# A change to a kernel

A Trainium2 kernel in raw Bass. Each change is traced through the code before it is run; then its result is given, and at the end why.

## The inputs

From the reference program:

~~~python
kernel_name = 'mk_gnn_ffn_d4_gnn_r8_c44b4f'
~~~

The reference program's inputs, by name, type and shape:

~~~text
x: float32 [1250, 512]
src: int32 [40000]
dst: int32 [40000]
edge_weight: float32 [40000]
L0_gnn_Wl0: float32 [512, 512]
L0_gnn_bl0: float32 [512]
L0_gnn_Wr0: float32 [512, 512]
L0_gnn_Wl1: float32 [512, 512]
L0_gnn_bl1: float32 [512]
L0_gnn_Wr1: float32 [512, 512]
L0_ffn_ln1_g: float32 [512]
L0_ffn_ln1_b: float32 [512]
L0_ffn_wq: float32 [512, 512]
L0_ffn_wk: float32 [512, 512]
L0_ffn_wv: float32 [512, 512]
L0_ffn_wo: float32 [512, 512]
L0_ffn_ln2_g: float32 [512]
L0_ffn_ln2_b: float32 [512]
L0_ffn_wr: float32 [512, 64]
L0_ffn_w1: float32 [64, 512, 256]
L0_ffn_b1: float32 [64, 256]
L0_ffn_w2: float32 [64, 256, 512]
L0_ffn_b2: float32 [64, 512]
L1_gnn_weight: float32 [512, 512]
L1_gnn_bias: float32 [512]
L1_ffn_gfc1_w: float32 [512, 512]
L1_ffn_gfc1_b: float32 [512]
L1_ffn_gfc2_w: float32 [8, 512]
L1_ffn_gfc2_b: float32 [8]
L1_ffn_W1: float32 [256, 512]
L1_ffn_b1: float32 [256]
L1_ffn_W2: float32 [512, 256]
L1_ffn_b2: float32 [512]
L1_ffn_ln_g: float32 [512]
L1_ffn_ln_b: float32 [512]
L1_ffn_tv_W1: float32 [8, 256, 512]
L1_ffn_tv_b1: float32 [8, 256]
L1_ffn_tv_W2: float32 [8, 512, 256]
L1_ffn_tv_b2: float32 [8, 512]
L1_ffn_tv_ln_g: float32 [8, 512]
L1_ffn_tv_ln_b: float32 [8, 512]
L2_gnn_W: float32 [3, 512, 512]
L2_gnn_b: float32 [3, 512]
L2_gnn_gamma: float32 [3, 512]
L2_gnn_beta: float32 [3, 512]
L2_ffn_Wr: float32 [512, 8]
L2_ffn_br: float32 [8]
L2_ffn_W1: float32 [8, 512, 512]
L2_ffn_b1: float32 [8, 512]
L2_ffn_W2: float32 [8, 512, 512]
L2_ffn_b2: float32 [8, 512]
L3_gnn_W: float32 [512, 512]
L3_gnn_b: float32 [512]
L3_ffn_ln1_g: float32 [512]
L3_ffn_ln1_b: float32 [512]
L3_ffn_ln2_g: float32 [512]
L3_ffn_ln2_b: float32 [512]
L3_ffn_wq: float32 [512, 512]
L3_ffn_bq: float32 [512]
L3_ffn_wk: float32 [512, 512]
L3_ffn_bk: float32 [512]
L3_ffn_wv: float32 [512, 512]
L3_ffn_bv: float32 [512]
L3_ffn_wo: float32 [512, 512]
L3_ffn_bo: float32 [512]
L3_ffn_router_w: float32 [512, 8]
L3_ffn_router_b: float32 [8]
L3_ffn_w1: float32 [8, 512, 256]
L3_ffn_b1: float32 [8, 256]
L3_ffn_w2: float32 [8, 256, 512]
L3_ffn_b2: float32 [8, 512]
~~~

## The kernel

This version passes the check below. Parts that the changes do not touch are left out, as marked.

~~~python
import concourse.bass as bass
from concourse import mybir
from contextlib import ExitStack, contextmanager
import numpy as np
N = 1250
D = 512
E = 40000
P = 125
T = N // P
C = D // 128
ET = E // P
RUN = 4
# ... lines 13 to 16 left out
CH = [(0, 500), (500, 500), (1000, 250)]
# ... lines 18 to 27 left out
    def __init__(self, eng, sem, base=0):
        self.eng, self.sem, self.base, self.n = eng, sem, base, 0
# ... lines 30 to 35 left out
def build_graph(nc, k, CT, WT, src_pt, dst_pt, w_pt, dst_rows, scr_minmax, scr_tab, beside):
    SLOTS = 8
    with ExitStack() as ctx:
        def sb(name, shape, dt=fp32):
            return ctx.enter_context(nc.sbuf_tensor(name, shape, dt))
        def sem(name):
            return ctx.enter_context(k.semaphore(nc, name))
# ... lines 43 to 62 left out
        ps = k.ps
# ... lines 64 to 66 left out
        with nc.Block() as block:
# ... lines 68 to 95 left out
            def _(v):
# ... lines 97 to 127 left out
                s.did(v.scalar_tensor_tensor(ov[:, 2, :], ov[:, 1, :], -1000.0, iot[:, :], ALU.mult, ALU.add))
                s.did(v.scalar_tensor_tensor(ov[:, 0, :], iot[:, :], 1.0, ov[:, 1, :], ALU.add, ALU.mult))
# ... lines 130 to 133 left out
                s.did(v.tensor_scalar(tl[:, 4:5], tl[:, 2:3], 1000.0, float(ET - 1), ALU.add, ALU.min))
# ... lines 135 to 137 left out
                s.did(v.tensor_scalar(ti[:, 0:1], tl[:, 5:6], 1.0, float(RUN - 2), ALU.max, ALU.add))
# ... lines 139 to 144 left out
                v.tensor_scalar(tl[:, 6:7], tf[:, 1:2], float(RUN), 1.0, ALU.mult, ALU.add).then_inc(lens_ready, 1)
# ... lines 146 to 158 left out
        def window(eng, w):
            entry = eng.snap(eng.value_load(tab[0:1, bass.ds(w * 4 + 3, 1)], min_val=0, max_val=2 ** 31 - 1))
# ... lines 161 to 166 left out
        with nc.Block() as block:
            @block.sync
            def _(sp):
                beside(sp)
            @block.vector
            def _(v):
                def onehots(tile, nth, base):
                    slot = bass.ds(nth % SLOTS, 1)
# ... lines 175 to 177 left out
                    v.tensor_scalar(ohs[:, slot, :].rearrange("p o n -> p (o n)"), io16[:, 0:N], sF[:, bass.ds(tile, 1)], None, ALU.is_equal)
                    v.scalar_tensor_tensor(
                        ohd[:, slot, :].rearrange("p o (a b) -> p (o a) b", a=4),
                        io16[:, bass.ds(base, WIN)].unsqueeze(1).broadcast_to([P, 4, WIN]),
                        dF[:, bass.ds(tile, 1)],
                        wp[:, bass.ds(tile, 1), :].rearrange("p o f -> p (o f)").unsqueeze(2).broadcast_to([P, 4, WIN]),
                        ALU.is_equal, ALU.mult).then_inc(onehots_ready, 1)
                with v.Fori(0, T) as i:
                    for j in range(WPT):
# ... lines 187 to 189 left out
                        with v.Fori(0, runs) as q:
# ... lines 191 to 193 left out
            def _(pe):
                pe.sem_inc(onehots_used, SLOTS)
                def add_tile(half, nth, start):
                    slot = bass.ds(nth % SLOTS, 1)
                    pe.wait_ge(onehots_ready, nth + 1)
                    for c, (c0, cn) in enumerate(CH):
# ... lines 200 to 213 left out
                with pe.Fori(0, T) as i:
                    for j in range(WPT):
# ... lines 216 to 219 left out
                        with pe.Fori(0, runs) as q:
# ... lines 221 to 227 left out
            def _(act):
# ... lines 229 to 236 left out
                def parts_to_columns(i, j):
                    act.wait_ge(parts_added, i * WPT + j + 1)
                    n = min(WIN, P - j * WIN)
                    for b, (s0, sn) in enumerate(SPLIT):
                        for half, mat in enumerate((CT, WT)):
                            act.activation(mat[:, s0:s0 + sn, bass.ds(i * P + j * WIN, n)],
                                           ps[0:P, 6 + b, 0:64 * sn].rearrange("p (s n) -> p s n", n=64)
                                           [:, :, WIN * half:WIN * half + n], ACT.Copy).then_inc(parts_out, 1)
                with act.Fori(0, T) as i:
# ... lines 246 to 250 left out
class Kit:
# ... lines 252 to 261 left out
    def semaphore(self, nc, name):
        with nc.semaphore(name) as s:
            yield s
        self.used_semaphores.append(s)
    def clear_semaphores(self, nc):
        todo, self.used_semaphores = self.used_semaphores, []
        with nc.Block() as block:
            @block.gpsimd
# ... lines 270 to 281 stand in the diff
def in_two(dst, src):
    return [(dst[0:120], src[0:120]), (dst[120:P], src[120:P])]
def norm_rows(nc, k, x, xn, xT=None, affine=None, eps=1e-5, beside=(), have_stats=False, later=()):
    with ExitStack() as ctx:
        def sb(name, shape, dt=fp32):
            return ctx.enter_context(nc.sbuf_tensor(k.name(name), shape, dt))
        def sem(name):
            return ctx.enter_context(k.semaphore(nc, k.name(name)))
        st = k.stats
        mv = sb("mean_var", [P, T, 2])
        sd = sb("std", [P, T])
        rs = sb("rstd", [P, T])
        stats, var_ready, std_ready, inv_ready = sem("stats"), sem("var_ready"), sem("std_ready"), sem("inv_ready")
# ... lines 295 to 301 stand in the diff
                    for i in range(T):
                        v.bn_stats(st[:, i, :], x[:, i, :]).then_inc(stats, 1)
                    v.wait_ge(stats, T)
                for i in range(T):
                    v.bn_aggr(mv[:, i, :], st[:, i, :]).then_inc(stats, 1)
                v.wait_ge(stats, T if have_stats else 2 * T)
                v.tensor_scalar(sd[:, :], mv[:, :, 1], eps, None, ALU.add).then_inc(var_ready, 1)
                v.wait_ge(std_ready, 1)
                v.reciprocal(rs[:, :], sd[:, :]).then_inc(inv_ready, 1)
                v.wait_ge(inv_ready, 1)
                for i in range(T):
                    v.tensor_scalar(xn[:, i, :], x[:, i, :], mv[:, i, 0:1], rs[:, i:i + 1], ALU.subtract, ALU.mult)\
# ... lines 314 to 319 stand in the diff
                    copy_transposed(act, k, xT, transposed, copied, affine)
            if xT is not None:
                @block.tensor
                def _(pe):
                    transpose_rows(pe, k, xn, transposed, copied, rows_ready)
def transpose_rows(pe, k, xn, transposed, copied, rows_ready=None):
    g = 0
    for c0, cn in CH:
# ... lines 328 to 337 left out
def copy_transposed(act, k, xT, transposed, copied, affine=None):
    g = 0
    for c0, cn in CH:
        for c in range(C):
# ... lines 342 to 344 left out
            else:
                act.activation(xT[:, c, c0:c0 + cn], k.ps[:, g % 8, 0:cn], ACT.Identity,
                               bias=affine[1][:, c:c + 1], scale=affine[0][:, c:c + 1]).then_inc(copied, 1)
            g += 1
def transpose_only(nc, k, xn, xT, beside=()):
    with k.semaphore(nc, k.name("loaded")) as loaded, k.semaphore(nc, k.name("transposed")) as transposed, \
            k.semaphore(nc, k.name("copied")) as copied:
        with nc.Block() as block:
            loads_beside(block, loaded, beside)
# ... lines 354 to 359 left out
def load(nc, k, pairs):
    with k.semaphore(nc, k.name("loaded")) as loaded:
        with nc.Block() as block:
            @block.sync
            def _(sp):
                for dst, src in pairs:
                    sp.dma_start(dst, src).then_inc(loaded, 16)
                sp.wait_ge(loaded, 16 * len(pairs))
def stats_behind(v, k, x, i, done):
    if i:
        v.wait_ge(done, i)
        v.bn_stats(k.stats[:, i - 1, :], x[:, i - 1, :])
def rows_product(nc, k, terms, bias, finish, stats_of=None, biased=None):
    (engine, take), = finish.items()
    with k.semaphore(nc, k.name("summed")) as summed, k.semaphore(nc, k.name("taken")) as taken, \
            k.semaphore(nc, k.name("bias_added")) as bias_added:
        with nc.Block() as block:
# ... lines 377 to 385 left out
            def takes(eng):
                for i in range(T):
                    eng.wait_ge(summed, i + 1)
                    psum = k.ps[0:P, i % 8, :]
                    if bias is not None:
                        eng.tensor_tensor(biased[:, i % 2, :], psum, bias[:, :], ALU.add).then_inc(bias_added, 1)
# ... lines 392 to 402 left out
def columns_product(nc, k, terms, mchunks, take, reuse=None, beside=(), vector=None):
    with k.semaphore(nc, k.name("summed")) as summed, k.semaphore(nc, k.name("taken")) as taken, \
            k.semaphore(nc, k.name("loaded")) as loaded:
        with nc.Block() as block:
            loads_beside(block, loaded, beside)
            @block.tensor
            def _(pe):
                g = 0
                for m in range(mchunks):
                    for c0, cn in CH:
# ... lines 413 to 425 left out
            def _(act):
                g = 0
                for m in range(mchunks):
                    for n, (c0, cn) in enumerate(CH):
# ... lines 430 to 436 left out
def add_rows(out, base=None):
    return {"vector": lambda v, i, psum: v.tensor_tensor(out[:, i, :], (out if base is None else base)[:, i, :],
                                                         psum, ALU.add)}
def split(nc, k, pairs):
    with k.semaphore(nc, k.name("hi")) as hi_done:
        with nc.Block() as block:
            @block.scalar
            def _(act):
                for x, hi, lo in pairs:
# ... lines 446 to 448 left out
            def _(v):
                n = 0
                for x, hi, lo in pairs:
# ... lines 452 to 460 left out
def linear_split(nc, k, lhsT, w, bias, y, matrix=None, beside=()):
    with ExitStack() as ctx:
        def sem(name):
            return ctx.enter_context(k.semaphore(nc, k.name(name)))
        summed, y_hi, taken, loaded = sem("summed"), sem("y_hi"), sem("taken"), sem("loaded")
        g_hi, slab_used, bias_added = sem("g_hi"), sem("slab_used"), sem("bias_added")
        def full(i):
            return k.ps[0:P, i % 8, :] if bias is None else bias[1][:, i % 2, :]
# ... lines 469 to 472 left out
        with nc.Block() as block:
            @block.sync
            def _(sp):
# ... lines 476 to 482 left out
                for dst, src in beside:
                    sp.dma_start(dst, src).then_inc(loaded, 16)
                if beside:
                    sp.wait_ge(loaded, 16 * len(beside))
# ... lines 487 to 496 left out
            def _(act):
                for i in range(T):
# ... lines 499 to 501 left out
                    act.wait_ge(summed if bias is None else bias_added, i + 1)
                    act.activation(y[0][:, i, :], full(i), ACT.Copy).then_inc(y_hi, 1)
            @block.vector
            def _(v):
                for i in range(T):
# ... lines 507 to 510 left out
                    if bias is not None:
                        v.wait_ge(summed, i + 1)
                        v.tensor_tensor(full(i), k.ps[0:P, i % 8, :], bias[0][:, :], ALU.add).then_inc(bias_added, 1)
# ... lines 514 to 516 left out
def values(nc, k, x1, wraw, braw, V):
    with ExitStack() as ctx:
# ... lines 519 to 521 left out
        terms, parts = three_terms(x1, wp, C), [(wraw, *wp)]
# ... lines 523 to 534 left out
def attention(nc, k, x1, w_qk, b_qk, Vall, ctxT, room, spare, spare_free, late_loads, sums_dram):
    H, DH = 8, 64
    HALF = 5
    SCALE = DH ** -0.5
    with ExitStack() as ctx:
        def sb(name, shape, dt=fp32):
            return ctx.enter_context(nc.sbuf_tensor(k.name(name), shape, dt))
        def sem(name):
            return ctx.enter_context(k.semaphore(nc, k.name(name)))
        def pair(name, shape):
            return sb(name + "_hi", shape, f32r), sb(name + "_lo", shape, f32r)
        wraw = room(128, (C, 128))
        wph, wpl = pair("w", [128, C, 128])
        bias = b_qk is not None
        bcol = sb("b_cols", [128, 2])
        LOADS = 32 if bias else 16
        Q1, Q2 = sb("Q_hi_twice", [128, 2, N], f32r), sb("Q_lo_max", [DH + 1, 2, N], f32r)
        K1, K2 = sb("K_hi_lo", [128, 2, N], f32r), sb("K_hi_one", [DH + 1, 2, N], f32r)
# ... lines 553 to 558 left out
        INV = ((0, 600, room(DH, (600,))), (600, N - 600, sb("inv", [DH, N - 600])[:, :]))
        mx, mr, negm = sb("mx", [P, T, 3]), sb("mr", [P, T]), sb("negm", [P, T + 1], f32r)
        w_in, w_hi, w_split, ones_set = sem("w_in"), sem("w_hi"), sem("w_split"), sem("ones_set")
        proj_done, v_in, s_done, row_done = sem("proj_done"), sem("v_in"), sem("s_done"), sem("row_done")
        st_done, pv_done, qk_hi, row_hi = (sem(n) for n in ("st_done", "pv_done", "qk_hi", "row_hi"))
# ... lines 564 to 569 stand in the diff
        ROW = (SQ, SQ + 1, ST + 2)
        def three(pe, out, l, r, start, stop):
            pe.matmul(out, l[0], r[0], start=start, stop=False)
            pe.matmul(out, l[0], r[1], start=False, stop=False)
            return pe.matmul(out, l[1], r[0], start=False, stop=stop)
        def schedule(eng, tiles, between):
            first, second = range(HALF), range(HALF, T)
            tiles(0, 0, first, True, True)
            with eng.Fori(0, H // 2 - 1) as i:
                for j in range(2):
                    tiles(i * 2 + j, j, second, True, True)
                    between(i * 2 + j, j, bass.ds(i, 1), True, True)
                    tiles(i * 2 + (j + 1), 1 - j, first, True, True)
            tiles(H - 2, 0, second, True, False)
            between(H - 2, 0, slice(H // 2 - 1, H // 2), True, False)
            tiles(H - 1, 1, first, False, False)
            tiles(H - 1, 1, second, False, False)
            between(H - 1, 1, slice(H // 2 - 1, H // 2), False, False)
        with nc.Block() as block:
            @block.sync
# ... lines 590 to 599 stand in the diff
                    sp.wait_ge(sums_in, h * 32 + 16)
                    sp.dma_start(sums[:, 0, :], sums_dram[0, :].rearrange("(p q) -> p q", p=P)).then_inc(sums_in, 16)
                    sp.wait_ge(inv_ready, h + 1)
                    sp.dma_start(sums_dram[1, :].rearrange("(p q) -> p q", p=P), sums[:, 1, :]).then_inc(inv_in, 16)
# ... lines 604 to 619 stand in the diff
            def _(pe):
                pe.sem_inc(pv_done, 1)
                pe.sem_inc(lo_done, 2)
                pe.wait_ge(ones_set, 5)
                def project(h, between=lambda: None, row=None):
                    pe.wait_ge(w_split, h + 2)
                    for n, (c0, cn) in enumerate(CH):
                        if row is not None and ST + n == ROW[2]:
                            pe.wait_ge(row_hi, row)
                        o = ps[:, ST + n, 0:cn]
# ... lines 630 to 632 left out
                            if c == C - 1:
                                mm.then_inc(proj_done, 1)
                            between()
                def score(h, j, cc):
# ... lines 637 to 642 stand in the diff
                    c0, cn = CH[n]
                    if t >= 1:
                        pe.wait_ge(p_out, h * 30 + (3 * t + n - 2))
                    o = ps[0:P, ST + n, 0:cn]
                    pe.matmul(o, K1[:, j, P * t:P * t + P], Q1[:, j, c0:c0 + cn], start=True, stop=False)
                    pe.matmul(o, K2[:, j, P * t:P * t + P], Q2[:, j, c0:c0 + cn], start=False, stop=True)\
                        .then_inc(st_done, 1)
                def times_v(h, t, n):
                    c0, cn = CH[n]
# ... lines 652 to 657 left out
                def rest_times_v(h, t):
                    pe.wait_ge(p_lo, h * T + (t + 3))
                    for n, (c0, cn) in enumerate(CH):
# ... lines 661 to 663 left out
                def minus_max(h):
                    pe.wait_ge(negm_ready, h + 1)
                    for n, (c0, cn) in enumerate(CH):
                        for t in range(c0 // P, (c0 + cn) // P):
                            o = (P + 1) * (t - c0 // P)
                            mm = pe.matmul(ps[0:1, ROW[n], o:o + P + 1], negm[:, t:t + 1],
                                           eye[:, :], start=True, stop=True, skip_group_check=True)
                        mm.then_inc(row_done, 1)
                def tiles(h, j, those, has_next, has_second):
# ... lines 673 to 682 stand in the diff
                        if t == 1:
                            pe.wait_ge(ctx_out, h * 3 + 1)
                            pe.wait_ge(v_in, h * 2 + 2)
                        for n in range(3):
                            if t:
                                times_v(h, t - 1, n)
                            if has_next and n == 0:
# ... lines 690 to 692 left out
                def between(h, j, chunk, has_next, has_second):
# ... lines 694 to 696 left out
                    if has_next:
                        pe.wait_ge(p_out, h * 30 + 30)
                        minus_max(h + 1)
                    rest_times_v(h, T - 1)
# ... lines 701 to 716 stand in the diff
            def _(act):
                act.sem_inc(ctx_out, 1)
                def split_hi(h, through):
                    if through is not None:
                        act.wait_ge(proj_done, through)
                    act.wait_ge(w_in, h * LOADS + LOADS)
                    act.activation(wph[:, :, :], wraw[:, :, :], ACT.Copy).then_inc(w_hi, 1)
                def rounded(out, psum, b):
                    if bias:
                        return act.activation(out, psum, ACT.Identity, bias=b)
                    return act.activation(out, psum, ACT.Copy)
                def take_projections(h, j):
                    bq, bk = bcol[0:DH, j:j + 1], bcol[DH:128, j:j + 1]
                    for n, (c0, cn) in enumerate(CH):
# ... lines 731 to 737 stand in the diff
                        m = cn // P
                        act.activation(Q2[DH:DH + 1, j, c0:c0 + cn].rearrange("p (m q) -> p m q", m=m),
                                       ps[0:1, ROW[n], 0:m * (P + 1)].rearrange("p (m q) -> p m q", m=m)[:, :, 0:P],
                                       ACT.Copy).then_inc(row_hi, 1)
                def tiles(h, j, those, has_next, has_second):
                    for t in those:
                        act.wait_ge(pv_done, h * T + (max(t - 1, 0) + 1))
                        act.wait_ge(p_lo, h * T + (t + 1))
                        for n, (c0, cn) in enumerate(CH):
                            act.wait_ge(st_done, h * 30 + (3 * t + n + 1))
                            act.activation(PH[:, t % 2, c0:c0 + cn], ps[0:P, ST + n, 0:cn], ACT.Exp,
                                           scale=SCALE).then_inc(p_hi, 1)
                            act.activation(PT[:, t % 2, c0:c0 + cn], ps[0:P, ST + n, 0:cn], ACT.Exp,
# ... lines 751 to 753 left out
                def between(h, j, chunk, has_next, has_second):
                    act.wait_ge(norm_out, h * 2 + 2)
                    act.wait_ge(lo_done, h * T + (T + 2))
                    for n, (c0, cn) in enumerate(CH):
                        act.activation(cu[:, c0:c0 + cn], ps[:, ACC + n, 0:cn], ACT.Copy).then_inc(ctx_out, 1)
                    if has_next:
# ... lines 760 to 769 left out
            def _(pool):
                pool.sem_inc(norm_out, 2)
                def normalise(h, j, chunk):
                    pool.wait_ge(inv_in, h * 48 + 48)
                    pool.sem_inc(cu_ready, 1)
                    for c0, cn, inv in INV:
                        pool.tensor_tensor(ctxT[DH * j:DH * j + DH, chunk, c0:c0 + cn].rearrange("p o n -> p (o n)"),
                                           cu[0:DH, c0:c0 + cn], inv[:, :], ALU.mult).then_inc(norm_out, 1)
                    pool.wait_ge(norm_out, h * 2 + 4)
                last = []
                def tiles(h, j, those, has_next, has_second):
                    if last and HALF - 1 in those:
                        normalise(*last[0])
                def between(h, j, chunk, has_next, has_second):
# ... lines 784 to 787 left out
            def _(v):
# ... lines 789 to 795 left out
                v.memset(K2[DH:DH + 1, :, :].bitcast(fp32), 1.0).then_inc(ones_set, 1)
                v.memset(negm[:, :].bitcast(fp32), 0.0).then_inc(ones_set, 1)
                v.memset(VH[:, :, DH:128].bitcast(fp32), 1.0).then_inc(ones_set, 1)
                v.memset(VL[:, :, DH:128].bitcast(fp32), 0.0).then_inc(ones_set, 1)
                v.tensor_copy(eye[:, :], k.ident[0:P, 0:P + 1]).then_inc(ones_set, 1)
                def rest(out, psum, hi, b):
                    if bias:
                        return v.scalar_tensor_tensor(out, psum, b, hi, ALU.add, ALU.subtract)
                    return v.tensor_tensor(out, psum, hi, ALU.subtract)
# ... lines 805 to 820 stand in the diff
                        .then_inc(w_split, 1)
                def take_v(h):
                    v.tensor_copy(VH[:, :, 0:DH], Vall[:, :, bass.ds(h * DH, DH)]).then_inc(v_in, 1)
                    v.wait_ge(v_in, h * 2 + 1)
                    v.tensor_tensor(VL[:, :, 0:DH], Vall[:, :, bass.ds(h * DH, DH)], VH[:, :, 0:DH].bitcast(fp32),
                                    ALU.subtract).then_inc(v_in, 1)
                def maxima(h, t):
                    for n, (c0, cn) in enumerate(CH):
                        cc = 3 * t + n
                        v.wait_ge(s_done, h * 30 + (cc + 1))
                        v.tensor_reduce(mx[:, t, n:n + 1], ps[0:P, SQ + cc % 2, 0:cn], AX.X, ALU.max)\
# ... lines 832 to 841 left out
                def tiles(h, j, those, has_next, has_second):
                    for t in those:
                        if has_next:
# ... lines 845 to 851 left out
                def between(h, j, chunk, has_next, has_second):
                    if has_next:
                        negate(h + 1)
                    remainder(h, T - 1)
                    if has_next:
# ... lines 857 to 871 left out
def route(nc, k, yT, wr, br, E_, topk, cap, keep_last, r):
    with ExitStack() as ctx:
        def sb(name, shape, dt=fp32):
            return ctx.enter_context(nc.sbuf_tensor(k.name(name), shape, dt))
        def sem(name):
            return ctx.enter_context(k.semaphore(nc, k.name(name)))
# ... lines 878 to 896 left out
        ps = k.ps
# ... lines 898 to 906 left out
        with nc.Block() as block:
# ... lines 908 to 915 left out
            def _(pe):
# ... lines 917 to 936 left out
                for n, (c0, cn) in enumerate(CH):
# ... lines 938 to 941 left out
            def _(act):
# ... lines 943 to 945 left out
                for n, (c0, cn) in enumerate(CH):
                    act.activation(r.gateT[:, c0:c0 + cn], ps[0:E_, 5 + n, 0:cn], ACT.Copy).then_inc(gT_out, 1)
            @block.vector
            def _(v):
# ... lines 950 to 959 left out
                s.did(v.tensor_reduce(m1[:, :], W[:, :, :], AX.X, ALU.add))
# ... lines 961 to 978 left out
                if topk == 2:
                    v.tensor_tensor(M16[:, :, :], OH[:, 0, :, :], OH[:, 1, :, :], ALU.add).then_inc(masks, 1)
# ... lines 981 to 986 left out
                if cap is None:
# ... lines 988 to 991 left out
                    for b in range(1, N // (2 * P)):
                        s.did(v.scalar_tensor_tensor(blk[:, 0, :], cnt[:, :], float(2 * P * b), blk[:, 0, :],
                                                     ALU.is_gt, ALU.add))
# ... lines 995 to 998 left out
                    for e in range(1, E_):
                        s.did(v.tensor_tensor(blk[:, 2, e:e + 1], blk[:, 2, e - 1:e], blk[:, 0, e - 1:e], ALU.add))
# ... lines 1001 to 1005 left out
                    s.did(v.tensor_tensor(POS[:, :, :], POS[:, :, :],
                                          blk[:, 1, :].unsqueeze(1).broadcast_to([P, T, E_]), ALU.add))
                    s.wait()
                for c in range(topk):
                    s.did(v.tensor_tensor(W[:, :, :], OH[:, c, :, :], POS[:, :, :], ALU.mult))
                    s.wait()
                    s.did(v.tensor_reduce(pk[:, c, :], W[:, :, :], AX.X, ALU.add))
# ... lines 1013 to 1018 left out
                else:
# ... lines 1020 to 1023 left out
                    for c in range(2):
                        s.did(v.scalar_tensor_tensor(tmp[:, 2 + c, :], ix[:, c, :], float(cap), tmp[:, c, :],
                                                     ALU.mult, ALU.add))
# ... lines 1027 to 1034 left out
                    for c in range(2):
                        s.did(v.tensor_tensor(r.put[:, c, :], tmp[:, c, :], spare[:, c, :], ALU.add))
                    s.wait()
                    if keep_last:
# ... lines 1039 to 1044 left out
                        for c in range(2):
                            s.did(v.tensor_scalar(tmp[:, c, :], tmp[:, c, :], -1.0, 1.0, ALU.mult, ALU.add))
                        s.wait()
                    else:
                        s.did(v.tensor_tensor(m1[:, :], top[:, :, 0], top[:, :, 1], ALU.add))
# ... lines 1050 to 1058 left out
                if topk == 2:
# ... lines 1060 to 1062 left out
                    v.tensor_tensor(G[:, :, :], W[:, :, :], PR[:, :, :], ALU.add).then_inc(gates_ready, 1)
# ... lines 1064 to 1066 left out
def experts(nc, k, r, rows_in, E_, F, R, tiles, func, w1, b1, w2, affine, buf, ybuf, dynamic, room=None, residual=None):
    FC = F // 128
    EPG = 2 if tiles == 1 else 1
    RING = 4
    ROUNDS = E_ // (RING * EPG)
    with ExitStack() as ctx:
        def sb(name, shape, dt=fp32):
            return ctx.enter_context(nc.sbuf_tensor(k.name(name), shape, dt))
        def sem(name):
            return ctx.enter_context(k.semaphore(nc, k.name(name)))
# ... lines 1077 to 1088 left out
        w_in, w_used = [sem(f"w_in{g}") for g in range(RING)], [sem(f"w_used{g}") for g in range(RING)]
# ... lines 1090 to 1093 left out
        ps = k.ps
        def group(eng, i, g, body):
            e = i * RING + g
            if dynamic:
                n = eng.snap(eng.value_load(r.tab[0:1, 0, bass.ds(e, 1)], min_val=1, max_val=N // (2 * P)))
                first = eng.snap(eng.value_load(r.tab[0:1, 1, bass.ds(e, 1)], min_val=0, max_val=r.max_blocks))
                with eng.Fori(0, n) as q:
# ... lines 1101 to 1103 left out
        def run(eng, body, after=None):
            with eng.Fori(0, ROUNDS) as i:
# ... lines 1106 to 1109 left out
        def run_ahead(eng, ahead, body, after=None):
# ... lines 1111 to 1124 left out
            with eng.Fori(0, ROUNDS - 1) as i:
# ... lines 1126 to 1129 left out
        def rows_of(u, s):
            return bass.ds(nc.s_assert_within(u * (2 * R) + s * R, 0, r.rows - R,
# ... lines 1132 to 1134 left out
        with nc.Block() as block:
# ... lines 1136 to 1144 left out
            def _(pool):
                for c in range(r.topk):
                    for t in range(T):
                        pool.indirect_dma_start(buf, bass.IndirectOffsetOnAxis(ap=r.put[:, c, t:t + 1], axis=0),
# ... lines 1149 to 1160 left out
            def _(pe):
# ... lines 1162 to 1175 left out
                def products(i, u, g, parity):
                    pe.wait_ge(w_in[g], (i + 1) * (48 * EPG))
# ... lines 1178 to 1196 left out
            def _(act):
                def weights(i, g):
                    act.wait_ge(w_used[g], i + 1)
                    for x_ in range(EPG):
                        e = (i * RING + g) * EPG + x_
                        act.dma_start(w1s[:, g * EPG + x_, :, :], w1[bass.ds(e, 1)].rearrange("o p c f -> p (o c) f"))\
                            .then_inc(w_in[g], 16)
                        act.dma_start(w2s[:, g * EPG + x_, :, :],
                                     w2[bass.ds(e, 1)].rearrange("o (c p) n -> p (o c) n", p=128))\
                            .then_inc(w_in[g], 16)
                        act.dma_start(b1s[:, g * EPG + x_, :], b1[bass.ds(e, 1)].rearrange("o p f -> p (o f)"))\
                            .then_inc(w_in[g], 16)
                def hidden(i, u, g):
                    for s in range(2):
                        act.wait_ge(h_done[s], u + 1)
                        for m in range(FC):
                            act.activation(hT[:, s, m, :], ps[:, 4 * s + 1, R * m:R * m + R], func,
                                           bias=b1s[:, g * EPG + second(s), m:m + 1]).then_inc(h_out[s], 1)
# ... lines 1215 to 1218 left out
                with act.Fori(0, ROUNDS - 1) as i:
# ... lines 1220 to 1226 left out
            def _(v):
                v.sem_inc(y_out[0], 1)
                v.sem_inc(y_out[1], 1)
                if residual is not None:
                    x, res = residual
                    v.tensor_tensor(x[:, :, :], x[:, :, :], res[:, :, :], ALU.add)
                def affine_rows(u, parity, used):
                    for s in range(2):
# ... lines 1235 to 1238 left out
                        else:
                            for c in range(C):
                                last = v.tensor_scalar(xbT[:, s, parity, c, :], ps[:, 4 * s, R * c:R * c + R],
                                                       affine[0][:, c:c + 1], affine[1][:, c:c + 1], ALU.mult,
                                                       ALU.add)
# ... lines 1244 to 1250 left out
def combine(nc, k, r, x, b2, ybuf, E_, out=None):
    with ExitStack() as ctx:
        Y = ctx.enter_context(nc.sbuf_tensor(k.name("Y"), [P, 4, D], fp32))
        got = [k.gpsimd_dma_semaphore(nc, "got") for _ in range(4)]
        used, summed, taken, stored = (ctx.enter_context(k.semaphore(nc, k.name(n)))
                                       for n in ("y_used", "summed", "taken", "stored"))
        K_ = r.topk
        with nc.Block() as block:
# ... lines 1259 to 1266 left out
            def _(pool):
                for n in range(K_ * T):
# ... lines 1269 to 1271 left out
                    pool.indirect_dma_start(Y[:, n % 4, :], None, ybuf,
                                            bass.IndirectOffsetOnAxis(ap=r.get[:, c, t:t + 1], axis=0))\
# ... lines 1274 to 1282 left out
            def _(v):
                for t in range(T):
                    v.wait_ge(summed, t + 1)
                    v.tensor_tensor(x[:, t, :], x[:, t, :], k.ps[0:P, t % 8, :], ALU.add).then_inc(taken, 1)
                    v.wait_ge(taken, t + 1)
                    for c in range(K_):
                        n = t * K_ + c
                        v.wait_ge(got[n % 4], 16 * (n // 4 + 1))
                        v.scalar_tensor_tensor(x[:, t, :], Y[:, n % 4, :], r.gate[:, c, t:t + 1], x[:, t, :],
                                               ALU.mult, ALU.add).then_inc(used, 1)
# ... lines 1293 to 1322 left out
def l0_gnn(nc, k, a, x, matrix):
    with ExitStack() as ctx:
# ... lines 1325 to 1333 left out
        norm_rows(nc, k, x, x, hT, beside=weights(0))
        linear_split(nc, k, hT, wl, None, u, (matrix, G, matrix_slabs(x)))
        rows_product(nc, k, three_terms(G, u, T) + [(hT, wr, C)], bl, relu_rows(x), biased=biased)
        transpose_only(nc, k, x, hT, beside=weights(1))
        linear_split(nc, k, hT, wl, None, u, beside=in_two(x, rowtiles(a["x"])))
# ... lines 1339 to 1341 left out
def add_relu(x):
    return {"vector": lambda v, i, psum: v.scalar_tensor_tensor(x[:, i, :], psum, 0.0, x[:, i, :], ALU.max, ALU.add)}
def transformer(nc, k, a, x128, pre, E_, F, cap, func, keep_last, buf, ybuf, x_spill, sums_dram, out=None):
    with ExitStack() as ctx:
# ... lines 1346 to 1352 left out
        norm_rows(nc, k, x, res, have_stats=True, later=[(to, what, x_out) for to, what in in_two(rowtiles(x_spill), x)],
                  beside=[(g1[:, :], a[pre + "ln1_g_c"]), (b1[:, :], a[pre + "ln1_b_c"]),
                                         (g2[:, :], a[pre + "ln2_g_c"]), (b2[:, :], a[pre + "ln2_b_c"])])
        bias = pre + "bo" in a
        with ExitStack() as c2:
            room = Room(Gf)
            ctxT, Vplace = room(128, (C, N)), room(128, (T, D))
            wv, bv = Vplace[:, 0:C, :], Vplace[0:1, C:C + 1, :] if bias else None
# ... lines 1361 to 1364 left out
            with ExitStack() as c3:
                xn = sb(c3, "xn", [P, T, D])
                norm_rows(nc, k, res, xn, ctxT, (g1, b1),
                          beside=[(wv, kchunks(a[pre + "wv"]))]
                          + ([(bv[:, 0, :], row(a[pre + "bv"]))] if bias else []))
            split(nc, k, [(ctxT, *pair)])
            values(nc, k, pair, wv, bv, Vplace[0:P])
            attention(nc, k, pair, a[pre + "wqk"], a[pre + "bqk"] if bias else None, Vplace[0:P], ctxT, room, spare, x_out,
                      [(wo[:, :, :], kchunks(a[pre + "wo"]))]
                      + ([(bo[:, :], a[pre + "bo"].partition_broadcast(P))] if bias else []), sums_dram)
            rows_product(nc, k, [(ctxT, wo, C)], bo if bias else None, add_rows(res), res, biased)
        yn, xnT = sb(ctx, "yn", [P, T, D]), sb(ctx, "xnT", [128, C, N])
        b2r, wr, br = sb(ctx, "b2r", [E_, D]), sb(ctx, "wr", [128, C, E_]), sb(ctx, "br", [1, E_])
        norm_rows(nc, k, res, yn, xnT, (g2, b2), have_stats=True,
                  beside=in_two(x, rowtiles(x_spill)) + [(b2r[:, :], a[pre + "b2"]), (wr[:, :, :], kchunks(a[pre + ("router_w" if bias else "wr")]))]
                  + ([(br[:, :], row(a[pre + "router_b"]))] if bias else []))
        r = Routing(nc, k, ctx, E_, 2, cap)
        route(nc, k, xnT, wr, br[:, :] if bias else None, E_, 2, cap, keep_last, r)
# ... lines 1383 to 1386 left out
def graph_layer(nc, k, x, w_dram, b_dram, matrix, inner_bias, finish):
    with ExitStack() as ctx:
# ... lines 1389 to 1391 left out
        with nc.sbuf_tensor(k.name("xn"), [P, T, D], fp32) as xn:
            norm_rows(nc, k, x, xn, xT, beside=[(w[:, :, :], kchunks(w_dram)), (b[:, :], b_dram.partition_broadcast(P))])
# ... lines 1394 to 1403 left out
def l2_gnn(nc, k, a, x, matrix):
    with ExitStack() as ctx:
        def sb(name, shape):
            return ctx.enter_context(nc.sbuf_tensor(k.name(name), shape, fp32))
        def sem(name):
            return ctx.enter_context(k.semaphore(nc, k.name(name)))
# ... lines 1410 to 1415 left out
        with nc.sbuf_tensor(k.name("xn"), [P, T, D], fp32) as xn:
            norm_rows(nc, k, x, xn, xT, beside=weights(0) + [(cols[:, :, :, :], a["L2_gnn_bgb"])])
        G, h = pair_of(nc, k, ctx, "G", [P, T, N]), pair_of(nc, k, ctx, "h", [P, T, D])
        slabs = sb("slabs", [P, 2, N])
        for l in range(3):
            steps, var_ready, std_ready, scale_ready = sem("steps"), sem("var"), sem("std"), sem("scale_ready")
            linear_split(nc, k, xT, w, None, h, (matrix, G, slabs) if l == 0 else None)
            columns_product(nc, k, three_terms(h, G, T), C, lambda act, m, ch, n, psum:
                            act.activation(xT[:, m, ch[0]:ch[0] + ch[1]], psum, ACT.Identity,
                                           bias=cols[:, 0, l, m:m + 1]),
                            beside=weights(l + 1) if l < 2 else ())
            with nc.Block() as block:
                @block.vector
                def _(v):
                    s = Steps(v, steps)
                    for m in range(C):
                        for n, (c0, cn) in enumerate(CH):
# ... lines 1433 to 1437 left out
                    v.tensor_scalar(sc[:, :], mv[:, :, 1], 1e-5, None, ALU.add).then_inc(var_ready, 1)
# ... lines 1439 to 1447 left out
                def _(act):
# ... lines 1449 to 1451 left out
                    for m in range(C):
                        act.activation(xT[:, m, :], xT[:, m, :], ACT.Relu, bias=sh[:, m:m + 1],
                                       scale=sc[:, m:m + 1])
        turned, taken = sem("turned"), sem("taken")
        with nc.Block() as block:
# ... lines 1457 to 1466 left out
            def _(v):
                for i in range(T):
                    v.wait_ge(turned, i + 1)
                    v.tensor_tensor(x[:, i, :], x[:, i, :], k.ps[0:P, i % 8, :], ALU.add).then_inc(taken, 1)
                    stats_behind(v, k, x, i, taken)
                stats_behind(v, k, x, T, taken)
def l2_ffn(nc, k, a, x, buf, ybuf):
    E_, F = 8, 512
    with ExitStack() as ctx:
# ... lines 1476 to 1479 left out
        norm_rows(nc, k, x, xn, xT, have_stats=True, beside=[(wr[:, :, :], kchunks(a["L2_ffn_Wr"])), (br[:, :], row(a["L2_ffn_br"])),
# ... lines 1481 to 1485 left out
def l1_ffn(nc, k, a, x):
    E_, F, FC = 8, 256, 2
    with ExitStack() as ctx:
        def sb(c_, name, shape):
            return c_.enter_context(nc.sbuf_tensor(k.name(name), shape, fp32))
        def sem(name):
            return ctx.enter_context(k.semaphore(nc, k.name(name)))
# ... lines 1493 to 1497 left out
        with ExitStack() as c2:
# ... lines 1499 to 1506 left out
            norm_rows(nc, k, x, xn, xT, have_stats=True, beside=[
# ... lines 1508 to 1519 left out
            columns_product(nc, k, [(gw, xT, C)], C, lambda act, m, ch, n, psum:
                            act.activation(gh[:, (3 * m + n) % 4, 0:ch[1]], psum, ACT.Relu, bias=gb[:, m:m + 1],
# ... lines 1522 to 1524 left out
            with nc.Block() as block:
# ... lines 1526 to 1548 left out
                def _(v):
                    s = Steps(v, steps)
                    s.did(v.tensor_reduce(ghm[:, :], ghs[:, :, :], AX.X, ALU.add))
# ... lines 1552 to 1563 left out
                    s.did(v.tensor_tensor(gB[:, :], g2b[:, :], k.ps[:, 0, 0:E_], ALU.add))
                    v.tensor_tensor(gC[:, :], g2c[:, :], k.ps[0:E_, 1, 0:1], ALU.add).then_inc(rows_ready, 1)
# ... lines 1566 to 1570 left out
                    for e in range(E_):
                        if e:
                            v.wait_ge(accs, 2 * e)
                        v.scalar_tensor_tensor(W1f, tv1[:, e, :], gB[:, e:e + 1], W1f, ALU.mult, ALU.add)\
# ... lines 1575 to 1594 left out
def finish_graph(nc, k, CT, WT, W, w_spill, ah_spill, mean_spill):
    with ExitStack() as ctx:
        def sb(name, shape):
            return ctx.enter_context(nc.sbuf_tensor(k.name(name), shape, fp32))
        def sem(name):
            return ctx.enter_context(k.semaphore(nc, k.name(name)))
# ... lines 1601 to 1606 left out
        with nc.Block() as block:
# ... lines 1608 to 1654 left out
            def _(v):
# ... lines 1656 to 1659 left out
                v.tensor_scalar(cols[:, 0, :], k.ps[0:P, 5, 0:T], 1.0, None, ALU.add).then_inc(deg1, 1)
# ... lines 1661 to 1699 left out
def program(nc, a, out):
    k = Kit()
    with ExitStack() as ctx:
        k.lasting = ctx
        k.ps = ctx.enter_context(nc.psum_tensor("ps", [128, 8, 512], fp32))
# ... lines 1705 to 1723 left out
        with ExitStack() as c2:
# ... lines 1725 to 1737 left out
            def beside(sp):
# ... lines 1739 to 1826 left out
~~~

## The check

Each version is built for the chip and then run in the instruction-level simulator with its race detector on. The run must end, and the outputs must be finite and agree with the reference within bounds. A version can fail by a data race, a semaphore race, a deadlock, NaN or inf, wrong values, a read of memory that it has not written, or a refusal by the build. The simulator fills memory that was never written with NaN and refuses most reads of bytes that still belong to an earlier tile.

## Change 1, to the kernel above

~~~diff
--- before.py
+++ after.py
@@ -270,12 +270,10 @@
             def _(pool):
                 for s in todo:
                     pool.sem_clear(s)
-def loads_beside(block, sem, pairs, later=()):
+def loads_beside(block, sem, pairs):
     if pairs:
         @block.sync
         def _(sp):
-            for dst, src, done in later:
-                sp.dma_start(dst, src).then_inc(done, 16)
             for dst, src in pairs:
                 sp.dma_start(dst, src).then_inc(sem, 16)
             sp.wait_ge(sem, 16 * len(pairs))
@@ -295,7 +293,7 @@
         rows_ready, transposed, copied = sem("rows_ready"), sem("transposed"), sem("copied")
         loaded = sem("loaded")
         with nc.Block() as block:
-            loads_beside(block, loaded, beside, later)
+            loads_beside(block, loaded, beside)
             @block.vector
             def _(v):
                 if not have_stats:
@@ -314,6 +312,8 @@
                         .then_inc(rows_ready, 1)
             @block.scalar
             def _(act):
+                for dst, src, done in later:
+                    act.dma_start(dst, src).then_inc(done, 16)
                 act.wait_ge(var_ready, 1)
                 act.activation(sd[:, :], sd[:, :], ACT.Sqrt).then_inc(std_ready, 1)
                 if xT is not None:
@@ -564,6 +564,7 @@
         s_out, p_out, qk_lo, ctx_out = (sem(n) for n in ("s_out", "p_out", "qk_lo", "ctx_out"))
         negm_ready, inv_ready, norm_out = (sem(n) for n in ("negm_ready", "inv_ready", "norm_out"))
         sums_in, inv_in, late_in, cu_ready = (sem(n) for n in ("sums_in", "inv_in", "late_in", "cu_ready"))
+        q_up, k_in = sem("q_up"), sem("k_in")
         max_steps, p_hi, p_lo, lo_done = sem("max_steps"), sem("p_hi"), sem("p_lo"), sem("lo_done")
         ps = k.ps
         ACC, ST, SQ = 0, 3, 6
@@ -590,10 +591,10 @@
             def _(sp):
                 def load_weights(h, wait):
                     sp.wait_ge(w_split, wait)
-                    sp.dma_start(wraw[:, :, :], w_qk[bass.ds(h, 1)].rearrange("o p c n -> p (o c) n"))\
+                    sp.dma_start(wraw[:, :, :], w_qk[h])\
                         .then_inc(w_in, 16)
                     if bias:
-                        sp.dma_start(bcol[:, bass.ds(h % 2, 1)], b_qk[bass.ds(h, 1)].rearrange("o p n -> p (o n)")).then_inc(w_in, 16)
+                        sp.dma_start(bcol[:, h % 2:h % 2 + 1], b_qk[h]).then_inc(w_in, 16)
                 def turn_sums(h):
                     sp.wait_ge(ctx_out, h * 3 + 4)
                     sp.dma_start(sums_dram[0:1, :], cu[DH:DH + 1, :]).then_inc(sums_in, 16)
@@ -604,16 +605,23 @@
                     sp.wait_ge(inv_in, h * 48 + 16)
                     for c0, cn, inv in INV:
                         sp.dma_start(inv[:, :], sums_dram[1, c0:c0 + cn].partition_broadcast(DH)).then_inc(inv_in, 16)
+                def copy_keys(h, j):
+                    sp.wait_ge(qk_hi, h * 6 + 6)
+                    sp.dma_start(K2[0:DH, j, :].bitcast(fp32), K1[0:DH, j, :].bitcast(fp32)).then_inc(k_in, 16)
+                    sp.wait_ge(k_in, h * 16 + 16)
                 load_weights(0, 1)
                 sp.wait_ge(spare_free, 32)
                 for dst, src in late_loads:
                     sp.dma_start(dst, src).then_inc(late_in, 16)
                 load_weights(1, 2)
+                copy_keys(0, 0)
                 load_weights(2, 3)
-                with sp.Fori(0, H - 3) as h:
-                    load_weights(h + 3, h + 4)
-                    turn_sums(h)
-                with sp.Fori(H - 3, H) as h:
+                copy_keys(1, 1)
+                for h in range(H):
+                    if h < H - 3:
+                        load_weights(h + 3, h + 4)
+                    if h < H - 2:
+                        copy_keys(h + 2, h % 2)
                     turn_sums(h)
                 sp.wait_ge(late_in, 16 * len(late_loads))
             @block.tensor
@@ -637,6 +645,8 @@
                     t, (c0, cn) = cc // 3, CH[cc % 3]
                     if cc >= 2:
                         pe.wait_ge(s_out, h * 30 + (cc - 1))
+                    if cc % 12 == 0:
+                        pe.wait_ge(q_up, h * 3 + (cc // 12 + 1))
                     pe.matmul(ps[0:P, SQ + cc % 2, 0:cn], Q1[:, j, P * t:P * t + P], K1[:, j, c0:c0 + cn],
                               start=True, stop=True).then_inc(s_done, 1)
                 def score_t(h, j, t, n):
@@ -673,10 +683,11 @@
                     for t in those:
                         for n in range(3):
                             if t == 0:
-                                ready = h * 9 + (12 + 3 * n) if has_next else H * 9
+                                ready = h * 6 + (8 + 2 * n) if has_next else H * 6
                                 pe.wait_ge(qk_hi, ready)
                                 pe.wait_ge(qk_lo, ready)
                                 pe.wait_ge(row_hi, h * 3 + (n + 1))
+                                pe.wait_ge(k_in, h * 16 + 16)
                             score_t(h, j, t, n)
                             if has_next and n < 2:
                                 score(h + 1, 1 - j, 3 * t + n)
@@ -701,16 +712,16 @@
                     if has_second:
                         project(h + 2, row=h * 3 + 6)
                 project(0)
-                pe.wait_ge(qk_hi, 9)
-                pe.wait_ge(qk_lo, 9)
+                pe.wait_ge(qk_hi, 6)
+                pe.wait_ge(qk_lo, 6)
                 todo = iter(range(3 * T))
                 def next_scores(n=2):
                     for _ in range(n):
                         score(0, 0, next(todo))
                 next_scores(3 * T - 2 * len(CH) * C)
                 project(1, next_scores)
-                pe.wait_ge(qk_hi, 18)
-                pe.wait_ge(qk_lo, 18)
+                pe.wait_ge(qk_hi, 12)
+                pe.wait_ge(qk_lo, 12)
                 minus_max(0)
                 schedule(pe, tiles, between)
             @block.scalar
@@ -731,7 +742,6 @@
                         act.wait_ge(proj_done, h * 3 + (n + 1))
                         rounded(Q1[0:DH, j, c0:c0 + cn], ps[0:DH, ST + n, 0:cn], bq).then_inc(qk_hi, 1)
                         rounded(K1[0:DH, j, c0:c0 + cn], ps[DH:128, ST + n, 0:cn], bk).then_inc(qk_hi, 1)
-                        rounded(K2[0:DH, j, c0:c0 + cn], ps[DH:128, ST + n, 0:cn], bk).then_inc(qk_hi, 1)
                 def take_row(h, j):
                     for n, (c0, cn) in enumerate(CH):
                         act.wait_ge(row_done, h * 3 + (n + 1))
@@ -805,16 +815,17 @@
                 def take_projections(h, j):
                     bq, bk = bcol[0:DH, j:j + 1], bcol[DH:128, j:j + 1]
                     for n, (c0, cn) in enumerate(CH):
-                        v.wait_ge(qk_hi, h * 9 + (3 * n + 3))
+                        v.wait_ge(qk_hi, h * 6 + (2 * n + 2))
                         rest(K1[DH:128, j, c0:c0 + cn], ps[DH:128, ST + n, 0:cn],
                              K1[0:DH, j, c0:c0 + cn].bitcast(fp32), bk).then_inc(qk_lo, 1)
                         rest(Q2[0:DH, j, c0:c0 + cn], ps[0:DH, ST + n, 0:cn],
                              Q1[0:DH, j, c0:c0 + cn].bitcast(fp32), bq).then_inc(qk_lo, 1)
-                        if bias:
-                            v.tensor_scalar(Q1[DH:128, j, c0:c0 + cn], ps[0:DH, ST + n, 0:cn], bq, None, ALU.add)\
-                                .then_inc(qk_lo, 1)
-                        else:
-                            v.tensor_copy(Q1[DH:128, j, c0:c0 + cn], ps[0:DH, ST + n, 0:cn]).then_inc(qk_lo, 1)
+                        if n == 0:
+                            second_copy(j, c0, cn)
+                    for c0, cn in CH[1:]:
+                        second_copy(j, c0, cn)
+                def second_copy(j, c0, cn):
+                    v.tensor_copy(Q1[DH:128, j, c0:c0 + cn], Q1[0:DH, j, c0:c0 + cn].bitcast(fp32)).then_inc(q_up, 1)
                 def split_lo(h):
                     v.wait_ge(w_hi, h + 1)
                     v.tensor_tensor(wpl[:, :, :], wraw[:, :, :], wph[:, :, :].bitcast(fp32), ALU.subtract)\
~~~

### Trace

1. The hunks in order.
- `loads_beside` loses `later`; the call in `norm_rows` follows.
- `norm_rows`: the `later` stores move from the sync queue to the scalar queue, before `wait_ge(var_ready, 1)`. Semaphore `done`, which is `x_out`.
- `attention`: new semaphores `q_up`, `k_in`.
- `load_weights` takes plain integer indices on `w_qk`, `b_qk`, `bcol`.
- Sync queue: new `copy_keys` (DMA K1[0:DH] to K2[0:DH]); the two `Fori` loops become one Python loop.
- `score` waits `q_up` when `cc % 12 == 0`.
- PE `tiles`: `ready` goes from 9 to 6 per head, plus a `k_in` wait.
- PE prologue: 9 and 18 become 6 and 12.
- Scalar `take_projections` drops the K2 write.
- Vector `take_projections`: count 6, and `second_copy` writes Q1[DH:128] from Q1[0:DH] on `q_up`.

2. The `later` stores. `in_two(rowtiles(x_spill), x)` gives two stores, so `x_out` reaches 32, and `sp.wait_ge(spare_free, 32)` in `attention` meets exactly that. Is x overwritten while the stores are in flight? This call writes `res`, not x. The bytes reused as `spare` receive `late_loads` only after the wait for 32. The old sync queue did not wait for `done` inside `norm_rows` either; its final wait was on `sem` alone. The Trainium skill's DMA page makes ACT an HWDGE issuer like SP, so a plain copy is legal there. Closed by `sp.wait_ge(spare_free, 32)`.

3. Integer indices. The old view "o p c n -> p (o c) n" with o = 1 has shape [128, C, 128]; `w_qk[h]` has the same. `b_qk[h]` is p by n, [128, 1], matching `bcol[:, h % 2:h % 2 + 1]`. Every h reaching `load_weights` is now a Python int: 0, 1, 2, then 3 to 7 under `h < H - 3`. All eight heads load, with waits 1, 2, 3, then 4 to 8 as before.

4. Counts on `qk_hi`. The scalar engine now increments twice per chunk, Q1 then K1, six per head. Vector waits `h * 6 + (2 * n + 2)`: for head 0, 2, 4, 6. For head h+1, chunk n, the total is (h+1)*6 + 2n + 2 = h*6 + 8 + 2n, the new `ready`. The last head uses H*6 = 48. The prologue uses 6 and 12. These agree.

5. Counts on `qk_lo`. Vector increments on K1[DH:128] and Q2[0:DH], two per chunk, so `ready` holds for it too. Could PE overwrite a projection bank ST+n while vector still reads it? The removed third instruction read PSUM, but `second_copy` reads SBUF. The last PSUM reads of chunk n are the two `rest` operations, both counted. Bank release still holds.

6. Who guarantees Q1[DH:128] before PE reads it? `score` reads columns P*t to P*t+125. cc = 0..11 means t = 0..3, columns 0..499, chunk 0, waiting `h * 3 + 1`. cc = 12 is t = 4, column 500, chunk 1, waiting +2. cc = 24 is t = 8, column 1000, chunk 2, waiting +3. Vector issues copies in order 0, 1, 2. `score_t(h)` reads all chunks of Q1, but the head's 30 scores come earlier: head 0 has 6 + 12*2 = 30 in the prologue, and later heads have theirs during the previous head's `tiles`. The cc = 20 to 23 scores need no new wait, and cc = 24 is reached before the head's own `score_t`. Lines 690 to 692, holding the third score of each tile, are left out; the two visible per tile include cc = 0, 12 and 24 (3t for t = 0, 4, 8), so all three waits are visible.

7. `second_copy` hazards. It reads Q1[0:DH] after vector has waited for that chunk's `qk_hi`: chunk 0 at 2, chunks 1 and 2 after 6. Overwrite of Q1[DH:128] against PE reads of head h by head h+2: vector waits `qk_hi` of h+2, which follows `proj_done` of h+2, which PE issues after all `score_t(h)`; the skill's TensorE page says matmuls complete in program order. Scalar overwriting Q1[0:DH] for h+2 while `second_copy` of h reads it: scalar waits `proj_done` of h+2, and PE had waited `q_up` at h*3+3. Closed. The operand has one SBUF input at partition 0 and an output at 64, so the two-input quadrant rule is not engaged. The source is already rounded, so the copy changes no value.

8. `copy_keys` data. K1[0:DH, j] is complete for head h at `qk_hi` h*6+6. Both sides are bitcast to fp32, so there is no cast, which HWDGE could not do. The destination is rows 0..63; the ones row DH is left to the memset. K2 was previously rounded from the same PSUM with the same bias, so values match. The first reader, `score_t` at t = 0, waits `k_in` at h*16+16.

9. Can `k_in` be met by parts of two transfers? `sp.wait_ge(k_in, h * 16 + 16)` follows each transfer, so only one is in flight, and the multiple is reached only by the right one. Overwrite of K2[:, j] by h+2: the chain `score_t(h)`, `proj_done`, `qk_hi`, DMA orders it. Overwrite of K1[0:DH, j] for h+4 by scalar: `proj_done` of h+4 comes after PE waited `k_in` of h+2. Closed.

10. Deadlock at the start. Sync: load 0, late loads, load 1, copy 0 (needs 6), load 2, copy 1 (needs 12). Taking head 0 can need at most weights 0, or weights 1 if scalar splits them first; both are issued by then. Taking head 1 needs weights 1, also issued. PE in `tiles(0)` needs `k_in` 16, and in `tiles(1)` 32; both come before the loop.

11. Deadlock in the loop. h = 0: load 3 waits `w_split` 4, then copy 2 waits `qk_hi` 18, then `turn_sums(0)`. Is 18 reachable without `turn_sums(0)`? Scalar `between(0)` waits `norm_out` 2, given by `pool.sem_inc(norm_out, 2)`, copies `cu`, and takes head 2 on `proj_done` 9. PE `project(2)` needs `w_split` 4, already demanded of the old sync queue before `turn_sums(0)`, and `row_hi`, which follows `negate(1)`, the first item of vector's `between(0)`; `remainder(0, T - 1)` follows immediately. `qk_hi` comes from scalar alone, so a vector waiting for `sums_in` later, in the `tiles` after `between`, cannot block it. Vector lines 857 to 871 are left out, but those preconditions precede them.

12. Middle and last trips. h = 3: load 6, copy 5 needs `qk_hi` 36 from `between(3)`; `between(3)` needs `norm_out` 8, from normalising head 2, served by the previous trip's `turn_sums(2)`. h = 5: copy 7, slot 1, needs 48 from `between(5)`, the loop's last head with `has_second` true. h = 6, 7: only `turn_sums`. Slots: h % 2 equals (h+2) % 2. PE `tiles(h+2)` needs copy h+2, which sync places before `turn_sums(h)`. No cycle.

13. Weighing. The riskiest new access is the K2 DMA, closed by `pe.wait_ge(k_in, h * 16 + 16)` before the read and by the `proj_done`/`qk_hi` chain before the write. The riskiest wait is copy h+2 ahead of `turn_sums(h)`; its `qk_hi` is produced without that turn. No fault is found; the remaining doubt lies in the unprinted lines of scalar and vector `between`. The forecast is a pass.

Verdict before the run: it passes the check (chance of passing: 87 in 100).

### Result

The version passed the check. It also gave the right result on a Trainium2 chip.

## Why change 1 passed

A near version failed with a semaphore race:

~~~text
SemaphoreRace: PE (I-4515) waits for semaphore $212 k_in_149 >= 16, which can be met by SP (I-4256) (incremented it to 16) and also by SP (I-4260) (incremented it to 32): on hardware the wait may pass after either.
~~~

From that version to this one:

~~~diff
--- before.py
+++ after.py
@@ -609,4 +609,5 @@
                     sp.wait_ge(qk_hi, h * 6 + 6)
                     sp.dma_start(K2[0:DH, j, :].bitcast(fp32), K1[0:DH, j, :].bitcast(fp32)).then_inc(k_in, 16)
+                    sp.wait_ge(k_in, h * 16 + 16)
                 load_weights(0, 1)
                 sp.wait_ge(spare_free, 32)
~~~

The easiest place to break is the new semaphore `k_in`, which counts every key copy. `pe.wait_ge(k_in, h * 16 + 16)` must mean that the copy of head h has landed. `copy_keys` ends with `sp.wait_ge(k_in, h * 16 + 16)`, so the next copy is not issued until the last is complete, and only copy h can carry the count to that value.

The near version lacks just that line. `copy_keys(0, 0)` and `copy_keys(1, 1)` may then be in flight together. The message shows it: PE waiting for 16 can be met by the SP increment to 16 or by the one to 32. The two SP ids are most likely these two copies; the message does not name the buffers. The wait `qk_hi` 12 before copy 1 orders its source, not the end of copy 0.

The rule comes from the message (the wait for 16 can be met by the increment to 16 and also by the one to 32, so the second must be ordered after that wait or after the first) and from the Trainium skill's DMA page: DMAs complete in no fixed order, and two in flight on one semaphore can fill a count before the first has landed. On a chip the near version could let `score_t` read stale K2 rows; not run.

The other new ordering also holds: PE waits `q_up` at cc 0, 12 and 24, one per chunk copied.

The trace in hindsight. The forecast was right. Step 9 decided it: it asked whether parts of two transfers could meet `k_in` and closed on the very line the near version lacks. Recounted: `qk_hi` 6 per head, `ready` 8, 10, 12 for h = 0, the last head 48, copy 5 at 36 and `norm_out` 8 at h = 3. Step 2 rested on left-out lines for what `spare` overlays, and step 11 on unprinted parts of scalar and vector `between`. The pass settles the doubt in step 13 about a deadlock there, and the run on the chip gave the right result.

To carry over. When an engine copy is replaced by a DMA that counts on one semaphore for several transfers, and a consumer waits for the count of each transfer rather than for the total of those in flight, check that each next transfer is issued only after the full count of the one before it or after the consumer's wait for that count, or a consumer's wait can be met by the wrong transfer.
